# A change to a kernel

A Trainium2 kernel in raw Bass. Each change is traced through the code before it is run; then its result is given, and at the end why.

## The inputs

From the reference program:

~~~python
kernel_name = 'mk_gnn_preln_d1_gnn_r8_e85c33'
_drawn_inputs = setup_inputs
def setup_inputs(seed: int=0):
    np.random.seed(seed)
    _w = jnp.asarray
    def _rec_inputs():
        import jax
        import jax.numpy as jnp
        _gk = jax.random.key(seed)
        x = -6.415e-05 + 1 * jax.random.normal(jax.random.fold_in(_gk, 1), (1250, 1024), jnp.float32)
        src = jax.random.randint(jax.random.fold_in(_gk, 2), (20000,), 0, 1250, jnp.int32)
        dst = jax.random.randint(jax.random.fold_in(_gk, 3), (20000,), 0, 1250, jnp.int32)
        _o = jnp.argsort(dst, stable=True)
        src = src[_o]
        dst = dst[_o]
        edge_type_8 = jax.random.randint(jax.random.fold_in(_gk, 12), (20000,), 0, 8, jnp.int32)
        return (x, src, dst, edge_type_8)
    x, src, dst, edge_type_8 = _rec_inputs()
    def _L0_gnn_setup():
        import jax, jax.numpy as jnp
        import numpy as np
        N, D, R, E = (1250, 1024, 8, 10000)
        def _rgcn(x, edge_index, edge_type, weight, root, bias):
            src, dst = (edge_index[0], edge_index[1])
            msgs = x[src]
            out = x @ root + bias
            n = x.shape[0]
            for r in range(weight.shape[0]):
                mask = (edge_type == r).astype(x.dtype)
                sums = jax.ops.segment_sum(msgs * mask[:, None], dst, num_segments=n)
                cnt = jax.ops.segment_sum(mask, dst, num_segments=n)
                mean = sums / jnp.maximum(cnt, 1.0)[:, None]
                out = out + mean @ weight[r]
            return out
        key = jax.random.key(seed)
        ks = jax.random.split(key, 8)
        s = 1.0 / np.sqrt(D)
        x = jax.random.normal(ks[0], (N, D), dtype=jnp.float32)
        edge_index = jax.random.randint(ks[1], (2, E), 0, N, dtype=jnp.int64)
        edge_type = jax.random.randint(ks[2], (E,), 0, R, dtype=jnp.int64)
        weight = jax.random.normal(ks[3], (R, D, D), dtype=jnp.float32) * s
        root = jax.random.normal(ks[4], (D, D), dtype=jnp.float32) * s
        bias = jnp.zeros((D,), dtype=jnp.float32)
        w_gate = jax.random.normal(ks[5], (2 * D, D), dtype=jnp.float32) * (1.0 / np.sqrt(2 * D))
        b_gate = jnp.zeros((D,), dtype=jnp.float32)
        return {'x': x, 'edge_index': edge_index, 'edge_type': edge_type, 'weight': weight, 'root': root, 'bias': bias, 'w_gate': w_gate, 'b_gate': b_gate}
    _L0_gnn_all = _L0_gnn_setup()
    _L0_gnn_in = {k: v for k, v in _L0_gnn_all.items() if k in ('weight', 'root', 'bias', 'w_gate', 'b_gate')}
    del _L0_gnn_all
    return {'x': x, 'src': src, 'dst': dst, 'edge_type_8': edge_type_8, 'L0_gnn_weight': _L0_gnn_in['weight'], 'L0_gnn_root': _L0_gnn_in['root'], 'L0_gnn_bias': _L0_gnn_in['bias'], 'L0_gnn_w_gate': _L0_gnn_in['w_gate'], 'L0_gnn_b_gate': _L0_gnn_in['b_gate']}
def setup_inputs(seed=0):
    import zlib
    import numpy as np
    out = dict(_drawn_inputs(seed))
    spreads = {'L0_gnn_bias': (0.0, 0.1), 'L0_gnn_b_gate': (0.0, 0.1)}
    factors = {}
    for name, (base, spread) in spreads.items():
        noise = np.random.default_rng([zlib.crc32(name.encode()), seed]).standard_normal(out[name].shape)
        drawn = base * np.exp(spread * noise) if base else spread * noise
        out[name] = jnp.asarray(drawn.astype(out[name].dtype))
    for name, factor in factors.items():
        out[name] = (out[name] * factor).astype(out[name].dtype)
    return out
~~~

## The kernel

This version passes the check below. Parts that the changes do not touch are left out, as marked.

~~~python
from contextlib import ExitStack
import concourse.bass as bass
from concourse import mybir
F32 = mybir.dt.float32
F16 = mybir.dt.float16
BF16 = mybir.dt.bfloat16
F8 = mybir.dt.float8e4
I32 = mybir.dt.int32
U16 = mybir.dt.uint16
ALU = mybir.AluOpType
ACT = mybir.ActivationFunctionType
AX = mybir.AxisListType
P = 128
# ... lines 14 to 16 left out
def gated_rgcn_preln(nc, x, src, dst, edge_type, weight, root, bias, w_gate, b_gate, out):
    N, D = x.shape
# ... lines 19 to 22 left out
    DT = 125
    NJ = N // DT
# ... lines 25 to 29 left out
    HT = 5
    KH = 4
# ... lines 32 to 35 left out
    NS = len(SWEEPS)
    SPAN = [(r0 * NJ, r1 * NJ) for r0, r1 in SWEEPS]
    assert EP * EC == E and NJ * DT == N and 2 * NG + E // P + NS * (RING - 1) <= TMAX - RING and TMAX % RING == 0
    assert len(LT) == NJ and D == 2 * KH * P and R == 8 and NJ == 2 * HT
# ... lines 40 to 45 left out
    GEMMS = [f"rel{r}" for r in range(R)] + ["root", "gate_h", "gate_u"]
    NW = len(GEMMS)
    W_ROOT, W_GH, W_GU = GEMMS.index("root"), GEMMS.index("gate_h"), GEMMS.index("gate_u")
# ... lines 49 to 52 left out
    FIRST = [2 * NJ * w if w <= PLAIN else 2 * NJ * PLAIN + PH * HT * (w - PLAIN) for w in range(NW)]
# ... lines 54 to 56 left out
    def w_of(n):
        return max(w for w in range(NW) if FIRST[w] <= n)
    def unit(w, p, i):
        return FIRST[w] + p * HT + i
    def phase_end(w, p):
        return FIRST[w] + (p + 1) * HT
    A11, A12, S2, S3, S1, S4, A21, A22 = range(8)
    LHS = [A11, A12, S2, S3, S1, S4, A22]
    OUT_PH = [1, 4, 5, 6]
    OUT_AT = {1: (0, 0), 4: (1, 1), 5: (0, 1), 6: (1, 0)}
    def out_no(n):
# ... lines 68 to 72 left out
        p, i = divmod(n - FIRST[w], HT)
        return 2 * NJ * w + OUT_PH.index(p) * HT + i if p in OUT_AT else None
    def out_place(o):
# ... lines 76 to 79 left out
        k, i = divmod(q, HT)
        a, c = OUT_AT[OUT_PH[k]]
        return w, a * HT + i, c
    NO = 2 * NJ * (W_GH + 1)
# ... lines 84 to 87 left out
    for n in range(NU):
        w = w_of(n)
        p = (n - FIRST[w]) // HT
        if w < PLAIN or (w in (W_ROOT, W_GH) and p in (1, 5, 6)):
# ... lines 92 to 110 left out
    NCU = 4
    SCALE_U = {FIRST[W_GH] + 8 + 3 * j: j for j in range(NJ)}
    SPLIT_U = {n + 1: SCALE_U[n] for n in SCALE_U}
    TANH_U = {n + 2: SCALE_U[n] for n in SCALE_U}
    TURN_U = {n + 5: SCALE_U[n] for n in SCALE_U}
    CLOSED_U = {n + 4: SCALE_U[n] for n in SCALE_U}
    assert len(SCALE_U) == NJ and STEP_END[-1] + 4 <= min(SCALE_U) and max(TURN_U) + 2 < NU
    assert all(n + 1 >= phase_end(W_GH, 1 if j < HT else 3) for n, j in TURN_U.items())
    assert all(n + 3 <= FIRST[W_GU] + 2 * j for n, j in TURN_U.items())
# ... lines 120 to 122 left out
    S_AT = {41 + 3 * i: i for i in range(HT)}
    S_HIGH_AT = {42 + 3 * i: i for i in range(HT)}
    S_LOW_AT = {43 + 3 * i: i for i in range(HT)}
# ... lines 126 to 134 left out
    y_rows = [nc.dram_tensor(f"y_rows{i}", [(r1 - r0) * N, 2 * D], F16).ap() for i, (r0, r1) in enumerate(SWEEPS)]
    table_rows = nc.dram_tensor("table_rows", [P * TMAX, 1], I32).ap()
# ... lines 137 to 143 left out
    for w in range(PLAIN + 1, NW):
# ... lines 145 to 159 left out
    for w in range(PLAIN, NW):
# ... lines 161 to 170 left out
    for w in range(1, NW):
# ... lines 172 to 184 left out
    with ctx:
        def sb(name, shape, dt):
            return ctx.enter_context(nc.sbuf_tensor(name, shape, dt))
        def sem(name):
            return ctx.enter_context(nc.semaphore(name))
        hT = sb("hT", [P, 8, 2, KH, HT * P], F16)
        W = sb("W", [P, NHOME - 1, KH * HC], F32)
        Q = sb("Q", [P, HT, HC], F32)
        yhl = sb("yhl", [P, 4, 2, HC], F16)
        peek_out = sb("peek_out", [P, D], BF16)
        early = sb("early", [P, 10 * D], F32)
        edges = sb("edges", [P, TMAX, 2], I32)
        table_i = sb("table_i", [P, TMAX], I32)
        tb = sb("tb", [P, NG], F32)
        ident = sb("ident", [P, P], F32)
        ident_h = sb("ident_h", [P, P], F16)
        ones_f = sb("ones_f", [P, P], F32)
        ones_bf = sb("ones_bf", [P, P], BF16)
        before = sb("before", [P, P], BF16)
        groups = sb("groups", [NG, NG + NS], BF16)
        ones_h = sb("ones_h", [P, 2], F16)
        iota_d = sb("iota_d", [P, DT], F16)
        iota_g = sb("iota_g", [P, NG], F32)
        pair = sb("pair", [P, RING, 2], I32)
        onehot = sb("onehot", [P, RING, P], F16)
        bounds = sb("bounds", [P, NG + 1], I32)
        turns = sb("turns", [P, NS + 1], I32)
        turn_f = sb("turn_f", [P, 4, NS + 1], F32)
        tstart = sb("tstart", [P, NG], F32)
        ntile = sb("ntile", [NG, 4], F32)
        ltile = sb("ltile", [NG, P], BF16)
        warm = sb("warm", [P, 1], F32)
        held = sb("held", [P, LAG * NS], F32)
        stats = sb("stats", [P, 2, 2, 6], F32)
        mv = sb("mv", [P, 2, 2], F32)
        sd = sb("sd", [P, 2, 4], F32)
        inv = sb("inv", [P, 4], F32)
        wsum = sb("wsum", [P, NW, 8], F32)
        wtop = sb("wtop", [P, 2], F32)
        wspread = sb("wspread", [P, P], F32)
        wexp = sb("wexp", [P, 4], I32)
        wneg = sb("wneg", [P, 1], F32)
        wsc = sb("wsc", [P, NW + 1, 3], I32)
        urow = sb("urow", [P, 2], F32)
        uexp = sb("uexp", [P, 4], I32)
        usc = sb("usc", [P, NJ, 2], I32)
        zsc = sb("zsc", [P, NJ], F32)
        ps = ctx.enter_context(nc.psum_tensor("ps", [P, 8, 512], F32))
        homes = [W[:, i, :] for i in range(NHOME - 1)] + [early[:, 0:2 * D]]
        Wh = [a.bitcast(F16).rearrange("p (v k n) -> p v k n", v=2, k=KH) for a in homes]
        Wv = [a.bitcast(F16).rearrange("p (v m) -> p v m", v=2) for a in homes]
        C = early[:, 0:D].rearrange("p (b n) -> p b n", b=2)
        V = hT[:, A21, :, :, :].rearrange("p v k n -> p (v k n)").bitcast(F32).rearrange("p (i n) -> p i n", i=HT)
        yf = yhl[:, :, :, :].rearrange("p b v n -> p b (v n)").bitcast(F32)
        xbuf = early[:, 2 * D:4 * D].rearrange("p (b n) -> p b n", b=2)
        hbuf = early[:, 4 * D:6 * D].rearrange("p (b n) -> p b n", b=2)
        hilo = early[:, 6 * D:8 * D].bitcast(F16).rearrange("p (b n) -> p b n", b=2)
        sbuf_s = early[:, 6 * D:8 * D].rearrange("p (m k n) -> p m k n", m=4, k=KH)
        G = early[:, D:6 * D].bitcast(F16).rearrange("p (b n) -> p b n", b=RING)
        ub = early[:, 6 * D:9 * D].rearrange("p (b n) -> p b n", b=3)
        brow = early[:, 9 * D:10 * D]
        brow_gate = early[:, 0:D]
        uhl = [G[:, b, :] for b in (0, 1)]
        root_in = [G[:, b, :].bitcast(F32) for b in (2, 3)]
        cu = [ub[:, (NS * NJ - 3 + b) % 3, :] for b in range(3)] + [G[:, 4, :].bitcast(F32)]
        qflat = Q[:, :, :].rearrange("p i n -> p (i n)")
        src_i, dst_i, typ_i = (qflat[0:EP, b * EC:(b + 1) * EC].bitcast(I32) for b in range(3))
        src_f, dst_f, typ_f, grp, later_sweep, pos, hi_t, at_f = (qflat[0:EP, b * EC:(b + 1) * EC] for b in range(3, 11))
        SCAN = NG * EC
        sflat = hT[:, S2:S4 + 1, :, :, :].rearrange("p m v k n -> p (m v k n)").bitcast(F32)
        scan = sflat[0:EP, 0:SCAN // 2].bitcast(BF16)
        scan3 = scan.rearrange("p (g c) -> p g c", g=NG)
        pos3 = sflat[0:EP, 0:SCAN // 2].bitcast(U16).rearrange("p (g c) -> p g c", g=NG)
        hot = sflat[0:EP, SCAN // 2:SCAN // 2 + SCAN // 4].bitcast(F8)
        hot3 = hot.rearrange("p (g c) -> p g c", g=NG)
        assert 11 * EC <= HT * HC and SCAN // 2 + SCAN // 4 <= 4 * 2 * KH * HT * P // 2
        at_i = table_i[0:EP, 0:EC]
        eflat = edges[:, :, :].rearrange("p t b -> p (t b)")
        key, packed = eflat[:, 0:EC].bitcast(F32), eflat[:, EC:2 * EC]
        idx, dcol = pair[:, :, 0:1], pair[:, :, 1:2].bitcast(F32)
        NZ = 5
        flat = hT[:, 4:8, :, :, :].rearrange("p m v k n -> p (m v k n)").bitcast(F32)
        spare = [LAND[W_GU][3]] + [i for i in range(NHOME - 1) if i not in MAT[W_GU] and i not in LAND[W_GU]]
        fin = ([flat[:, i * D:(i + 1) * D] for i in range(10)] + [qflat[:, i * D:(i + 1) * D] for i in range(2)]
               + [early[:, i * D:(i + 1) * D] for i in range(2, 6)]
               + [W[:, i, c * D:(c + 1) * D] for i in spare for c in range(2)]
               + [yf[:, 2 * c:2 * c + 2, :].rearrange("p b n -> p (b n)") for c in range(2)])
        assert len(spare) == 3
        zh_in, h_in, x_in, t_in = ([fin[i] for i in at] for at in (
            (5, 6, 9, 16, 20), (0, 2, 4, 17, 21), (1, 3, 7, 18, 22), (10, 11, 8, 19, 23)))
        s = {n: sem(n) for n in (
            "consts0", "consts", "x_loaded0", "x_loaded1", "edges_loaded", "brow_loaded",
            "var_ready", "sd_ready", "scale_ready", "h_ready", "hi_ready", "lo_ready", "hs_stored0", "hs_stored1",
            "lnT_hi", "lnT_lo", "hT_hi", "hT_lo", "dve_step", "pool_step", "s_added", "s_high", "s_low", "pad_clear",
            *(f"w_landed{q}" for q in range(4)), "peeked", "peeked_first", "wtop_ready", "wall_ready", "wscale_ready",
            "w_hi", "w_lo", "t_ready",
            "factors_ready", "scan_ready", "totals_done", "ltile_ready", "bounds_done", "bounds_ready", "ranked", "pos_ready",
            "table_clear", "table_filled", *(f"scattered{b}" for b in range(SQ)), "table_loaded", "table_ready",
# ... lines 283 to 289 stand in the diff
            return wsc[:, NW if w == 0 and half else w, c:c + 1].bitcast(F32)
        def scale_no(w, half):
            return half + 1 if w == 0 else w + 2
        def quadrant(w, q):
            k0, n0 = (q % 2) * HC, (q // 2) * HC
            if w in REL:
                a = weight[REL[w], k0:k0 + HC, n0:n0 + HC]
            elif w == W_ROOT:
                a = root[k0:k0 + HC, n0:n0 + HC]
            elif w == W_GH:
                a = w_gate[D + k0:D + k0 + HC, n0:n0 + HC]
            else:
                a = w_gate[k0:k0 + HC, n0:n0 + HC]
            return a.rearrange("(k p) n -> p k n", p=P)
        def halves(n0, rows):
            return [(n0, 0, 112), (n0 + 112, 112, rows - 112)]
        def cols(i):
            return slice(i * P, (i + 1) * P)
        @block.sync
        def _(sp):
            def load_x(i):
                n0, rows = LT[i]
                if i >= 2:
                    sp.wait_ge(s["h_ready"], i - 1)
                sp.dma_start(xbuf[0:rows, i % 2, :], x[n0:n0 + rows, :]).then_inc(s[f"x_loaded{i % 2}"], 16)
            def store_h(i):
                n0, rows = LT[i]
                sp.wait_ge(s["h_ready"], i + 1)
                sp.dma_start(hs_rows[n0:n0 + rows, :], hbuf[0:rows, i % 2, :]).then_inc(s[f"hs_stored{i % 2}"], 16)
            def load_brow(to, b):
                sp.dma_start(to, b.unsqueeze(0).to_broadcast([P, D])).then_inc(s["brow_loaded"], 16)
            def land(w, q):
                sp.dma_start(homes[LAND[w][q]].rearrange("p (k n) -> p k n", k=KH), quadrant(w, q)).then_inc(
                    s[f"w_landed{q}"], 16)
            def store(o):
                w, j, c = out_place(o)
                n0, rows = LT[j]
                b = o % 4
                sp.wait_ge(s[YDONE], o + 1)
                if w in REL:
                    i = next(i for i in range(NS) if REL[w] < SWEEPS[i][1])
                    m0 = (REL[w] - SWEEPS[i][0]) * N + n0
                    sp.dma_start(y_rows[i][m0:m0 + rows, c * D:(c + 1) * D].rearrange("n (v m) -> n v m", v=2),
                                 yhl[0:rows, b, :, :]).then_inc(s[f"y_stored{b}"], 16)
                else:
                    to = root_rows if w == W_ROOT else zh_rows
                    sp.dma_start(to[n0:n0 + rows, c * HC:(c + 1) * HC], yf[0:rows, b, :]).then_inc(s[f"y_stored{b}"], 16)
            def load_u(k):
# ... lines 338 to 343 left out
            def store_u(k):
                sweep, j = STEPS[k]
                sp.wait_ge(s["u_added"], SPAN[sweep][0] + (j + 1) * (SWEEPS[sweep][1] - SWEEPS[sweep][0]))
                for n0, p0, rows in halves(*DTL[j]):
                    sp.dma_start(u_rows[n0:n0 + rows, :], ub[p0:p0 + rows, k % 3, :]).then_inc(s[f"u_stored{k % 3}"], 16)
            def store_closed(j):
                b = j % NCU
                sp.wait_ge(s["tanh_ready"], j + 1)
                for n0, p0, rows in halves(*DTL[j]):
                    sp.dma_start(u_rows[n0:n0 + rows, :], cu[b][p0:p0 + rows, :]).then_inc(s[f"cu_stored{b}"], 16)
            def load_part(j, part):
                b = j % NZ
                to, of = {"zh": (zh_in, zh_rows), "h": (h_in, hs_rows), "x": (x_in, x), "t": (t_in, u_rows)}[part]
                if part == "t":
                    sp.wait_ge(s[f"cu_stored{j % NCU}"], 32 * (j // NCU + 1))
# ... lines 359 to 376 left out
            for n in range(NU):
# ... lines 378 to 385 left out
                for to, q in LAND_AT.get(n, ()):
# ... lines 387 to 390 left out
                    elif to == 2:
                        sp.wait_ge(s["gemm_done"], FIRST[1])
                    elif to == 3 and q < 2:
                        sp.wait_ge(s["gemm_done"], FIRST[2])
# ... lines 395 to 397 left out
                if PLAIN <= w <= W_GH:
# ... lines 399 to 401 left out
                    if r == 15:
                        sp.wait_ge(s["gemm_done"], phase_end(w, 2))
# ... lines 404 to 415 left out
                if n == FIRST[W_GU]:
                    sp.wait_ge(s["gemm_done"], FIRST[W_GU])
# ... lines 418 to 437 left out
                if n == FIRST[W_GU] - 4:
                    sp.wait_ge(s["gemm_done"], phase_end(W_GH, 5))
# ... lines 440 to 443 left out
                    sp.wait_ge(s[YDONE], out_no(unit(W_GH, 5, HT - 1)) + 1)
# ... lines 445 to 464 left out
        def _(pool):
# ... lines 466 to 497 left out
            pool.memset(hT[:, A21:A22 + 1, :, :, (HT - 1) * P + PAD:HT * P], 0.0).then_inc(s["pad_clear"], 1)
# ... lines 499 to 535 left out
            def columns(t, b, rows):
                pool.wait_ge(s["tile_ready"], t + 1)
                pool.reg_alu(last_row, last_row, rows - 1, ALU.min)
                pool.tensor_copy(pair[:, b, :], eflat[:, bass.ds(t * 2, 2)]).then_inc(s["idx_ready"], 1)
# ... lines 540 to 581 left out
            def load_sum(j):
                k = len(STEPS) - NJ + j
                pool.wait_ge(s[f"u_stored{k % 3}"], 32 * u_stores(k))
                for n0, p0, rows in halves(*DTL[j]):
                    pool.dma_start(cu[j % NCU][p0:p0 + rows, :], u_rows[n0:n0 + rows, :]).then_inc(s[f"cu_loaded{j % NCU}"], 16)
# ... lines 587 to 589 left out
            pool.wait_ge(s["u_added"], NG)
            for b in range(3):
                pool.wait_ge(s[f"u_stored{(len(STEPS) - 3 + b) % 3}"], 32 * u_stores(len(STEPS) - 3 + b))
            for j in range(NCU):
# ... lines 594 to 598 left out
            for j in range(NJ):
                u = cu[j % NCU][0:DT, :]
                pool.wait_ge(s[f"cu_loaded{j % NCU}"], 32 * (j // NCU + 1))
                pool.wait_ge(s[f"root_loaded{j % 2}"], 32 * (j // 2 + 1))
                pool.tensor_tensor(u, u, root_in[j % 2][0:DT, :], ALU.add).then_inc(s["u_rooted"], 1)
                if j + 2 < NJ:
                    pool.wait_ge(s["u_rooted"], j + 1)
                    load_root(j + 2)
                if j >= 2 and j + 2 < NJ:
                    pool.wait_ge(s[f"cu_stored{(j - 2) % NCU}"], 32 * ((j - 2) // NCU + 1))
                    load_sum(j + 2)
        @block.scalar
        def _(act):
            peeks = [0]
            def peek(w, q):
                act.wait_ge(s[f"w_landed{q}"], 16 * (w + 1))
                for half in range(2):
                    if peeks[0]:
                        act.wait_ge(s["peeked"], peeks[0])
                    peeks[0] += 1
                    nc.scalar.activation(peek_out[:, :], homes[LAND[w][q]][:, half * D:(half + 1) * D], ACT.Abs,
                                         accum_out=wsum[:, w, 2 * q + half:2 * q + half + 1]).then_inc(s["peeked"], 1)
            def high_weights(w, c):
# ... lines 622 to 635 left out
                elif w == 1:
                    act.wait_ge(s["gemm_done"], 2 * NJ - 3)
                elif w <= PLAIN and c < 2:
                    act.wait_ge(s["gemm_done"], FIRST[w - 1] + NJ)
                elif c < 2:
                    act.wait_ge(s["gemm_done"], phase_end(w - 1, 4 + c))
                elif c == 2:
                    act.wait_ge(s["gemm_done"], FIRST[w])
                elif w == PLAIN:
                    act.wait_ge(s["gemm_done"], (FIRST[w], phase_end(w, 0), phase_end(w, 1), phase_end(w, 3))[c - 3])
                elif c == 4:
                    act.wait_ge(s["w_lo"], conv_no(w, 3) + 1)
                else:
                    act.wait_ge(s["gemm_done"], phase_end(w, {3: 0, 5: 1, 6: 3}[c]))
                at = LAND[w][c if is_plain(w) else SOURCE[c]]
                nc.scalar.activation(Wv[MAT[w][c]][:, 0, :], homes[at], ACT.Copy, scale=wscale(w, 0, c // 2)).then_inc(s["w_hi"], 1)
            def norm(i):
                rows, b = LT[i][1], i % 2
                act.wait_ge(s["var_ready"], i + 1)
                nc.scalar.activation(sd[0:rows, b, 0:1], sd[0:rows, b, 3:4], ACT.Sqrt).then_inc(s["sd_ready"], 1)
                act.wait_ge(s["scale_ready"], i + 1)
                if i >= 2:
                    act.wait_ge(s["lo_ready"], i - 1)
                    act.wait_ge(s[f"hs_stored{b}"], 16 * (i // 2))
                nc.scalar.activation(hbuf[0:rows, b, :], xbuf[0:rows, b, :], ACT.Relu, bias=sd[0:rows, b, 2:3],
                                     scale=sd[0:rows, b, 1:2]).then_inc(s["h_ready"], 1)
                act.wait_ge(s["h_ready"], i + 1)
                if i >= 2:
                    act.wait_ge(s["lnT_lo"], i - 1)
                nc.scalar.activation(hilo[0:rows, b, 0:D], hbuf[0:rows, b, :], ACT.Copy).then_inc(s["hi_ready"], 1)
            def turn_out(i):
                rows = LT[i][1]
                m, n0 = (A11, i * P) if i < HT else (A21, (i - HT) * P)
                act.wait_ge(s["lnT_hi"], i + 1)
                nc.scalar.activation(hT[:, m:m + 2, 0, :, n0:n0 + rows],
                                     ps[:, 4, :].bitcast(F16).rearrange("p (m k n) -> p m k n", m=2, n=P)[:, :, :, 0:rows],
                                     ACT.Copy).then_inc(s["hT_hi"], 1)
            def high_sums(i):
                act.wait_ge(s["s_added"], i + 1)
                act.wait_ge(s["pos_ready"], SQ)
                nc.scalar.activation(hT[:, S2:S4 + 1, 0, :, cols(i)], sbuf_s, ACT.Copy).then_inc(s["s_high"], 1)
            def finish(n):
                w = w_of(n)
                if w not in REL:
                    return
                p, i = divmod(n - FIRST[w], HT)
                o = out_no(n)
                if w < PLAIN:
                    j = out_place(o)[1]
                    rows = LT[j][1]
                    act.wait_ge(s["gemm_done"], n + 1)
                    if o >= 4:
                        act.wait_ge(s[f"y_stored{o % 4}"], 16 * (o // 4))
                    nc.scalar.activation(yhl[0:rows, o % 4, 0, :], ps[0:rows, n % 4, :], ACT.Copy,
                                         scale=2.0 ** -Y_BITS).then_inc(s["y_hi"], 1)
                elif p == 0:
                    act.wait_ge(s["gemm_done"], n + 1)
                    nc.scalar.activation(Q[:, i, :], ps[:, n % 4, :], ACT.Copy, scale=2.0 ** -Y_BITS).then_inc(s[COPIED], 1)
                elif o is not None:
# ... lines 695 to 700 stand in the diff
                    act.wait_ge(s["uT_a"], j - 1)
                    act.wait_ge(s["uT_b"], j - 1)
                nc.scalar.activation(uhl[j % 2][0:DT, 0:D], cu[j % NCU][0:DT, :], ACT.Copy,
                                     scale=usc[0:DT, j, 0:1].bitcast(F32)).then_inc(s["u_hi"], 1)
            def tanh_u(j):
                act.wait_ge(s["u_lo"], j + 1)
                u = cu[j % NCU][0:DT, :]
                nc.scalar.activation(u, u, ACT.Tanh).then_inc(s["tanh_ready"], 1)
# ... lines 709 to 719 stand in the diff
            peek(0, 0)
            turn_out(0)
            high_weights(0, 0)
            high_weights(0, 1)
            norm(1)
            peek(0, 2)
            turn_out(1)
            high_weights(0, 2)
            high_weights(0, 3)
            norm(2)
            for n in range(NU):
                if n in NORM_AT:
                    norm(NORM_AT[n])
                if n in TURN_AT:
                    turn_out(TURN_AT[n])
                if n - 1 in TURN_U:
                    u_out(TURN_U[n - 1])
                finish(n)
                if n in S_HIGH_AT:
                    high_sums(S_HIGH_AT[n])
                for w, q in PEEKS.get(n, ()):
# ... lines 741 to 746 stand in the diff
                    u_high(SPLIT_U[n])
        @block.vector
        def _(dve):
            steps = [0]
            def step(ins):
                steps[0] += 1
                ins.then_inc(s["dve_step"], 1)
                dve.wait_ge(s["dve_step"], steps[0])
            def stats_of(i):
                rows, b = LT[i][1], i % 2
                dve.wait_ge(s[f"x_loaded{b}"], 16 * (i // 2 + 1))
                if i >= 2:
                    dve.wait_ge(s["h_ready"], i - 1)
                nc.vector.bn_stats(stats[0:rows, b, 0, :], xbuf[0:rows, b, 0:512])
                step(nc.vector.bn_stats(stats[0:rows, b, 1, :], xbuf[0:rows, b, 512:1024]))
                step(nc.vector.bn_aggr(mv[0:rows, b, :], stats[0:rows, b, :, :].rearrange("p a f -> p (a f)")))
                nc.vector.tensor_scalar(sd[0:rows, b, 3:4], mv[0:rows, b, 1:2], 1e-5, 2.0 ** (-2 * H_BITS),
                                        ALU.add, ALU.mult).then_inc(s["var_ready"], 1)
                dve.wait_ge(s["sd_ready"], i + 1)
                step(nc.vector.reciprocal(sd[0:rows, b, 1:2], sd[0:rows, b, 0:1]))
                nc.vector.scalar_tensor_tensor(out=sd[0:rows, b, 2:3], in0=mv[0:rows, b, 0:1], scalar=-1.0,
                                               in1=sd[0:rows, b, 1:2], op0=ALU.mult,
                                               op1=ALU.mult).then_inc(s["scale_ready"], 1)
            def turn_out(i):
                rows = LT[i][1]
                m, n0 = (A11, i * P) if i < HT else (A21, (i - HT) * P)
                dve.wait_ge(s["lnT_lo"], i + 1)
                nc.vector.tensor_copy(hT[:, m:m + 2, 1, :, n0:n0 + rows],
                                      ps[:, 5, :].bitcast(F16).rearrange("p (m k n) -> p m k n", m=2, n=P)[:, :, :, 0:rows]).then_inc(
                                          s["hT_lo"], 1)
            def add_sums(i):
                def h(m, v):
                    return hT[:, m, v, :, cols(i)]
                a2, a3, a1, a4 = (sbuf_s[:, m, :, :] for m in range(4))
                if i == 0:
                    dve.wait_ge(s["pad_clear"], 1)
                    dve.wait_ge(s["hT_hi"], NJ)
                    dve.wait_ge(s["lnT_lo"], NJ)
                else:
                    dve.wait_ge(s["s_low"], i)
                step(nc.vector.tensor_tensor(a4, h(A21, 0), h(A21, 1), ALU.add))
                nc.vector.tensor_tensor(a1, h(A22, 0), a4, ALU.add).then_inc(s["dve_step"], 1)
                steps[0] += 1
                step(nc.vector.tensor_tensor(a3, h(A11, 0), a4, ALU.subtract))
                nc.vector.tensor_tensor(a1, a1, h(A22, 1), ALU.add).then_inc(s["dve_step"], 1)
                steps[0] += 1
                step(nc.vector.tensor_tensor(a3, a3, h(A11, 1), ALU.add))
                step(nc.vector.tensor_tensor(a2, a1, h(A11, 0), ALU.subtract))
                step(nc.vector.tensor_tensor(a2, a2, h(A11, 1), ALU.subtract))
                step(nc.vector.tensor_tensor(a4, h(A12, 0), a2, ALU.subtract))
                nc.vector.tensor_tensor(a4, a4, h(A12, 1), ALU.add).then_inc(s["s_added"], 1)
            def low_sums(i):
                dve.wait_ge(s["s_high"], i + 1)
                nc.vector.tensor_tensor(hT[:, S2:S4 + 1, 1, :, cols(i)], sbuf_s, hT[:, S2:S4 + 1, 0, :, cols(i)],
# ... lines 801 to 825 left out
            def weight_top(w, half=1):
                if w == 0:
                    dve.wait_ge(s["peeked"], 2 + 2 * half)
                    dve.wait_ge(s["peeked_first"], 2 + 2 * half)
                    step(nc.vector.tensor_reduce(wtop[:, 0:1], wsum[:, 0, 4 * half:4 * half + 4], AX.X, ALU.max))
                else:
                    dve.wait_ge(s["peeked"], 4 + 8 * w)
                    step(nc.vector.tensor_reduce(wtop[:, 0:1], wsum[:, w, :], AX.X, ALU.max))
                nc.vector.tensor_scalar(wspread[:, :], ones_f[:, :], wtop[:, 0:1], None, ALU.mult).then_inc(s["wtop_ready"], 1)
            def first_peek(q):
                dve.wait_ge(s[f"w_landed{q}"], 16)
                for half in range(2):
                    nc.vector.tensor_reduce(wsum[:, 0, 2 * q + half:2 * q + half + 1], homes[LAND[0][q]][:, half * D:(half + 1) * D],
                                            AX.X, ALU.max, apply_absolute_value=True).then_inc(s["peeked_first"], 1)
            def weight_scale(w, half=0):
                dve.wait_ge(s["wall_ready"], scale_no(w, half))
                step(nc.vector.tensor_reduce(wtop[:, 1:2], ps[:, 7, 0:P], AX.X, ALU.max))
                step(nc.vector.tensor_scalar(wexp[:, 3:4], wtop[:, 1:2].bitcast(I32), 23, None, ALU.logical_shift_right))
# ... lines 844 to 848 left out
                nc.vector.tensor_scalar(wsc[:, NW if w == 0 and half else w, :], wexp[:, 0:3], 23, None, ALU.arith_shift_left).then_inc(s["wscale_ready"], 1)
# ... lines 850 to 855 left out
            def sum_quadrants(w, c):
                b11, b21, b12, b22 = (homes[LAND[w][q]] for q in range(4))
                if c == 0:
                    dve.wait_ge(s["w_landed2"], 16 * (w + 1))
                    dve.wait_ge(s["w_landed3"], 16 * (w + 1))
                    dve.wait_ge(s["peeked"], 4 + 8 * w)
# ... lines 862 to 867 left out
            def tile_counts():
                dve.wait_ge(s["totals_done"], 1)
                step(nc.vector.tensor_scalar(ntile[:, 0:1], ps[0:NG, 7, 0:1], (P - 1) / 2, 1.0 / P, ALU.add, ALU.mult))
# ... lines 871 to 874 left out
            def group_bounds():
                dve.wait_ge(s["bounds_done"], 1)
                step(nc.vector.memset(turn_f[:, :, :], 0.0))
                step(nc.vector.tensor_scalar(turn_f[:, 0, 0:NS], ps[:, 7, NG:NG + NS], (RING - 1) / 2, 1.0 / RING, ALU.add, ALU.mult))
# ... lines 879 to 884 left out
                for i in range(NS):
                    a, b = SPAN[i]
                    step(nc.vector.tensor_scalar(tstart[:, a:b], ps[:, 7, a:b], turn_f[:, 3, i:i + 1], None, ALU.add))
# ... lines 888 to 890 left out
                nc.vector.tensor_tensor(tb[0:EP, :], ps[0:EP, 7, P:P + NG], tstart[0:EP, :], ALU.add).then_inc(s["bounds_ready"], 1)
# ... lines 892 to 901 left out
            def positions(b):
# ... lines 903 to 908 left out
                step(nc.vector.tensor_reduce(pos[:, q], pos3[:, :, q].rearrange("p g c -> p c g"), AX.X, ALU.add))
# ... lines 910 to 916 left out
            def table():
                dve.wait_ge(s["table_loaded"], 16)
                step(nc.vector.tensor_scalar(edges[:, :, 0], table_i[:, :], 7, None, ALU.logical_shift_right))
# ... lines 920 to 929 left out
            def finish_plain():
                while plain:
# ... lines 932 to 935 left out
                    nc.vector.scalar_tensor_tensor(out=yhl[0:rows, o % 4, 1, :], in0=ps[0:rows, m % 4, :], scalar=2.0 ** -Y_BITS,
                                                   in1=yhl[0:rows, o % 4, 0, :], op0=ALU.mult,
                                                   op1=ALU.subtract).then_inc(s[YDONE], 1)
            def finish(n):
                w = w_of(n)
                finish_plain()
                p, i = divmod(n - FIRST[w], HT)
                part = ps[:, n % 4, :]
# ... lines 944 to 966 left out
                if p == 0:
                    if w not in REL:
                        dve.wait_ge(s["gemm_done"], n + 1)
# ... lines 970 to 972 left out
                if p == 1 and w in REL:
                    dve.wait_ge(s[COPIED], FREED[n - HT][1])
                elif p in (1, 3, 4, 5):
                    dve.wait_ge(s[EVAC], FREED[n - HT][1])
                dve.wait_ge(s["gemm_done"], n + 1)
# ... lines 978 to 991 left out
                        scaled(to, scale, of)
                        scaled(Q[:, i, :], c, Q[:, i, :]).then_inc(s[EVAC], 1)
                    else:
                        scaled(to, scale, of).then_inc(s[EVAC], 1)
                finish_later()
                if w in REL and o is not None:
                    later.append(o)
            def prepare_tile(j):
                step(nc.vector.tensor_scalar(zsc[0:DT, j:j + 1], usc[0:DT, j, 1:2].bitcast(F32), wscale(W_GU, 1)[0:DT],
                                             2.0 ** H_BITS, ALU.mult, ALU.mult))
                zh, h, xx, t = (a[j % NZ][0:DT, :] for a in (zh_in, h_in, x_in, t_in))
                dve.wait_ge(s[f"z_loaded{j % NZ}"], 128 * (j // NZ + 1))
                nc.vector.scalar_tensor_tensor(out=xx, in0=h, scalar=2.0 ** -H_BITS, in1=xx, op0=ALU.mult,
                                               op1=ALU.add).then_inc(s["dve_step"], 1)
                steps[0] += 1
                step(nc.vector.scalar_tensor_tensor(out=t, in0=h, scalar=-2.0 ** -H_BITS, in1=t, op0=ALU.mult, op1=ALU.add))
                step(nc.vector.tensor_tensor(zh, zh, t, ALU.mult))
                step(nc.vector.tensor_tensor(xx, zh, xx, ALU.add))
            def finish_tile(n):
                j, half = ORDER_U[n - FIRST[W_GU]]
                c = slice(half * HC, (half + 1) * HC)
                dve.wait_ge(s["gemm_done"], n + 1)
                nc.vector.scalar_tensor_tensor(out=zh_in[j % NZ][0:DT, c], in0=ps[0:DT, n % 4, :], scalar=zsc[0:DT, j:j + 1],
                                               in1=t_in[j % NZ][0:DT, c], op0=ALU.mult, op1=ALU.mult).then_inc(s[EVAC], 1)
                dve.wait_ge(s[EVAC], FREED[n][1])
                nc.vector.tensor_tensor(zh_in[j % NZ][0:DT, c], zh_in[j % NZ][0:DT, c], x_in[j % NZ][0:DT, c],
                                        ALU.add).then_inc(s["res_ready"], 1)
            def add_group(g):
                sweep, j, r = group(g)
                k = sweep * NJ + j
                b = k % 3
                if r == SWEEPS[sweep][0]:
                    if sweep:
                        dve.wait_ge(s[f"u_loaded{b}"], 32 * u_loads(k))
                    elif k >= 3:
                        dve.wait_ge(s[f"u_stored{b}"], 32 * (k // 3))
                end = dve.value_load(bounds[0:1, g + 1:g + 2], min_val=2, max_val=TMAX)
                dve.wait_ge(s["onehot_free"], end + RING)
                step(nc.vector.tensor_scalar(inv[0:DT, 0:1], ps[0:DT, 6, 0:1], 1.0, wscale(W_OF[r], 2)[0:DT], ALU.max, ALU.mult))
                step(nc.vector.reciprocal(inv[0:DT, 1:2], inv[0:DT, 0:1]))
                if r == 0:
                    step(nc.vector.tensor_scalar(inv[0:DT, 2:3], ps[0:DT, 6, 0:1], 1.0, wscale(0, 2, 1)[0:DT], ALU.max, ALU.mult))
                    step(nc.vector.reciprocal(inv[0:DT, 3:4], inv[0:DT, 2:3]))
                sums = ps[0:DT, 4:6, :].rearrange("p b n -> p (b n)")
                if r == 0:
                    step(nc.vector.tensor_scalar(ub[0:DT, b, 0:HC], ps[0:DT, 4, :], inv[0:DT, 1:2], None, ALU.mult))
                    nc.vector.tensor_scalar(ub[0:DT, b, HC:D], ps[0:DT, 5, :], inv[0:DT, 3:4], None, ALU.mult).then_inc(s["u_added"], 1)
                else:
# ... lines 1040 to 1049 stand in the diff
                nc.vector.tensor_scalar(usc[0:DT, j, :], uexp[0:DT, 0:2], 23, None, ALU.arith_shift_left).then_inc(s["us_ready"], 1)
            def u_low(j):
                dve.wait_ge(s["u_hi"], j + 1)
# ... lines 1053 to 1066 stand in the diff
            first_peek(1)
            dve.wait_ge(s["consts"], NCONST)
            weight_top(0, 0)
            weight_scale(0, 0)
            turn_out(0)
            stats_of(1)
            low_weights(0, 0)
            low_weights(0, 1)
            first_peek(3)
            weight_top(0, 1)
            turn_out(1)
            weight_scale(0, 1)
            stats_of(2)
            low_weights(0, 2)
            low_weights(0, 3)
            for n in range(NU):
                if n in NORM_AT:
                    stats_of(NORM_AT[n])
                if n in TURN_AT:
# ... lines 1086 to 1093 stand in the diff
                    if n == FIRST[W_GU]:
                        finish_later()
                    if ORDER_U[n - FIRST[W_GU]][1] == 0:
                        prepare_tile(ORDER_U[n - FIRST[W_GU]][0])
                    finish_tile(n)
                for g in REST.get(n, ()):
                    add_group(g)
                if n in S_AT:
                    add_sums(S_AT[n])
                if n in S_LOW_AT:
                    low_sums(S_LOW_AT[n])
                for b in SCAN_AT.get(n, ()):
                    scan_part(b)
                if n == TOTALS_AT + 1:
                    tile_counts()
                if n == BOUNDS_AT + 1:
                    group_bounds()
                if n == TABLE_AT:
                    table()
                for w, c in QSUMS.get(n, ()):
                    sum_quadrants(w, c)
                if n in TOPS:
                    weight_top(TOPS[n])
                if n - 3 in TOPS:
                    weight_scale(TOPS[n - 3])
                for w, c in LOWS.get(n, ()):
                    low_weights(w, c)
                if n in POSITIONS_AT:
                    positions(POSITIONS_AT[n])
                if n in SCALE_U:
                    row_scale(SCALE_U[n])
                if n in SPLIT_U:
                    u_low(SPLIT_U[n])
        @block.tensor
        def _(pe):
            seen = set()
            def turn_h(i):
                rows = LT[i][1]
                for v, bank, ready, turned, freed in ((0, 4, "hi_ready", "lnT_hi", "hT_hi"), (1, 5, "lo_ready", "lnT_lo", "hT_lo")):
                    pe.wait_ge(s[ready], i + 1)
                    if i >= 1:
                        pe.wait_ge(s[freed], i)
                    half = ps[:, bank, :].bitcast(F16)
                    for k in range(2 * KH):
                        last = nc.tensor.transpose(half[:, k * P:k * P + rows],
                                                   hilo[0:rows, i % 2, v * D + k * P:v * D + (k + 1) * P], ident_h[0:rows, 0:rows])
                    last.then_inc(s[turned], 1)
            def weight_max(w, half=0):
                pe.wait_ge(s["wtop_ready"], scale_no(w, half))
                nc.tensor.matmul(ps[:, 7, 0:P], wspread[:, :], ident[:, :], start=True, stop=True).then_inc(s["wall_ready"], 1)
            def totals():
                pe.wait_ge(s["scan_ready"], SN)
                pe.wait_ge(s["wscale_ready"], scale_no(1, 0))
                nc.tensor.matmul(ps[0:EP, 7, P:P + NG], before[0:EP, 0:EP], scan3[:, :, EC - 1], start=True, stop=True)
                nc.tensor.matmul(ps[0:NG, 7, 0:1], scan3[:, :, EC - 1], ones_bf[0:EP, 0:1], start=True,
                                 stop=True).then_inc(s["totals_done"], 1)
            def group_sums():
                pe.wait_ge(s["ltile_ready"], 1)
                nc.tensor.matmul(ps[:, 7, 0:NG + NS], ltile[:, :], groups[:, :], start=True, stop=True).then_inc(s["bounds_done"], 1)
            def sum_tile(t, first):
# ... lines 1154 to 1157 left out
                for half in range(2):
                    for part in range(2):
                        nc.tensor.matmul(ps[0:DT, 4 + half, :], hot_t,
                                         rows[:, bass.ds(ring_slot * (2 * D) + (half * D + part * HC), HC)],
                                         start=first and part == 0, stop=True, skip_group_check=True)
                nc.tensor.matmul(ps[0:DT, 6, 0:2], hot_t, ones_h[:, :], start=first, stop=True,
                                 skip_group_check=True).then_inc(s["onehot_free"], 1)
            def sum_first(g):
                t0 = pe.value_load(bounds[0:1, g:g + 1], min_val=0, max_val=TMAX - RING)
                if g:
                    pe.wait_ge(s["u_added"], g)
# ... lines 1169 to 1176 left out
            def turn_u(j, half):
                pe.wait_ge(s["u_lo"], j + 1)
                if j == 0:
                    pe.wait_ge(s["u_added"], NG)
                else:
                    pe.wait_ge(s["uT_b_out" if half else "uT_a_out"], j)
                o = ps[:, 4 + half, :].bitcast(F16)
# ... lines 1184 to 1189 left out
                last.then_inc(s["uT_b" if half else "uT_a"], 1)
            def product(n, m, n0, rows, w, c, k, first, stop):
                for v_h, v_w in ((0, 0), (0, 1), (1, 0)):
                    last = nc.tensor.matmul(ps[0:rows, n % 4, :], hT[:, m, v_h, k, n0:n0 + rows], Wh[MAT[w][c]][:, v_w, k, :],
                                            start=(first and v_h + v_w == 0), stop=(stop and v_h == 1))
                return last
            def half_tile(n):
                w = w_of(n)
                if w < PLAIN:
                    j, half = ORDER[w][n - FIRST[w]]
                    rows, n0 = LT[j][1], (j % HT) * P
                    m = A11 if j < HT else A21
# ... lines 1202 to 1204 left out
                else:
                    j, half = ORDER_U[n - FIRST[w]]
                    rows, n0 = DT, (j % HT) * DT
                    m = A11 if j < HT else S2
                    pe.wait_ge(s["uT_a_out"], j + 1)
                    pe.wait_ge(s["uT_b_out"], j + 1)
# ... lines 1211 to 1220 left out
                last.then_inc(s["gemm_done"], 1)
            def winograd(n):
                w = w_of(n)
                p, i = divmod(n - FIRST[w], HT)
# ... lines 1225 to 1230 left out
                last.then_inc(s["gemm_done"], 1)
# ... lines 1232 to 1234 left out
            for n in range(NU):
# ... lines 1236 to 1254 left out
                if n in TURN_U:
                    turn_u(TURN_U[n], 0)
                if n - 1 in TURN_U:
                    turn_u(TURN_U[n - 1], 1)
# ... lines 1259 to 1275 left out
~~~

## The check

Each version is built for the chip and then run in the instruction-level simulator with its race detector on. The run must end, and the outputs must be finite and agree with the reference within bounds. A version can fail by a data race, a semaphore race, a deadlock, NaN or inf, wrong values, a read of memory that it has not written, or a refusal by the build. The simulator fills memory that was never written with NaN and refuses most reads of bytes that still belong to an earlier tile.

## Change 1, to the kernel above

~~~diff
--- before.py
+++ after.py
@@ -283,7 +283,7 @@
             "gemm_done", COPIED, EVAC, YDONE, "y_hi", *(f"y_stored{b}" for b in range(4)),
             "ring_clear", "idx_ready", *(f"gathered{b}" for b in range(RING)), "onehot_free", "tile_ready",
             *(f"u_loaded{b}" for b in range(3)), *(f"u_stored{b}" for b in range(3)),
-            "u_added", *(f"cu_loaded{b}" for b in range(4)), *(f"cu_stored{b}" for b in range(4)), "root_loaded0", "root_loaded1", "u_rooted", "us_ready", "u_hi", "u_lo", "tanh_ready", "uT_a", "uT_b", "uT_a_out", "uT_b_out",
+            "u_added", *(f"cu_loaded{b}" for b in range(4)), *(f"cu_stored{b}" for b in range(4)), "root_loaded0", "root_loaded1", "u_rooted", "u_summed", "us_ready", "u_hi", "u_lo", "tanh_ready", "uT_a", "uT_b", "uT_a_out", "uT_b_out",
             *(f"z_loaded{b}" for b in range(NZ)), "res_ready", *(f"out_stored{b}" for b in range(NZ)))}
         block = ctx.enter_context(nc.Block())
         def wscale(w, c, half=0):
@@ -695,6 +695,11 @@
                     act.wait_ge(s[EVAC], FREED[n][1])
                     act.wait_ge(s[f"y_stored{o % 4}"], 16 * (o // 4))
                     nc.scalar.activation(yhl[:, o % 4, 0, :], C[:, o % 2, :], ACT.Copy).then_inc(s["y_hi"], 1)
+            def u_size(j):
+                act.wait_ge(s["u_rooted"], j + 1)
+                act.wait_ge(s["peeked"], 2 + 8 * NW) if j == 0 else act.wait_ge(s["u_summed"], j)
+                nc.scalar.activation(peek_out[0:DT, :], cu[j % NCU][0:DT, :], ACT.Abs,
+                                     accum_out=urow[0:DT, j % 2:j % 2 + 1]).then_inc(s["u_summed"], 1)
             def u_high(j):
                 act.wait_ge(s["us_ready"], j + 1)
                 if j >= 2:
@@ -709,11 +714,12 @@
             def u_out(j):
                 n0 = (j % HT) * DT
                 m = A11 if j < HT else S2
-                act.wait_ge(s["uT_a"], j + 1)
                 act.wait_ge(s["gemm_done"], phase_end(W_GH, 1 if j < HT else 3))
-                nc.scalar.activation(hT[:, m, :, :, n0:n0 + DT],
-                                     ps[:, 4, :].bitcast(F16).rearrange("p (v k n) -> p v k n", v=2, n=P)[:, :, :, 0:DT],
-                                     ACT.Copy).then_inc(s["uT_a_out"], 1)
+                for bank, turned, out_of in ((4, "uT_a", "uT_a_out"), (5, "uT_b", "uT_b_out")):
+                    act.wait_ge(s[turned], j + 1)
+                    nc.scalar.activation(hT[:, m + bank - 4, :, :, n0:n0 + DT],
+                                         ps[:, bank, :].bitcast(F16).rearrange("p (v k n) -> p v k n", v=2, n=P)[:, :, :, 0:DT],
+                                         ACT.Copy).then_inc(s[out_of], 1)
             act.wait_ge(s["consts0"], 3)
             nc.scalar.activation(warm[:, :], ones_f[:, 0:1], ACT.Sqrt)
             norm(0)
@@ -741,6 +747,8 @@
                     peek(w, q)
                 for w, c in HIGHS.get(n, ()):
                     high_weights(w, c)
+                if n in SCALE_U:
+                    u_size(SCALE_U[n])
                 if n in TANH_U:
                     tanh_u(TANH_U[n])
                 if n in SPLIT_U:
@@ -1040,10 +1048,8 @@
                     nc.vector.scalar_tensor_tensor(out=ub[0:DT, b, :], in0=sums, scalar=inv[0:DT, 1:2], in1=ub[0:DT, b, :],
                                                    op0=ALU.mult, op1=ALU.add).then_inc(s["u_added"], 1)
             def row_scale(j):
-                u = cu[j % NCU][0:DT, :]
-                dve.wait_ge(s["u_rooted"], j + 1)
-                step(nc.vector.tensor_reduce(urow[0:DT, 0:1], u, AX.X, ALU.max, apply_absolute_value=True))
-                step(nc.vector.tensor_scalar(uexp[0:DT, 3:4], urow[0:DT, 0:1].bitcast(I32), 23, None, ALU.logical_shift_right))
+                dve.wait_ge(s["u_summed"], j + 1)
+                step(nc.vector.tensor_scalar(uexp[0:DT, 3:4], urow[0:DT, j % 2:j % 2 + 1].bitcast(I32), 23, None, ALU.logical_shift_right))
                 step(nc.vector.tensor_scalar(uexp[0:DT, 2:3], uexp[0:DT, 3:4], -1.0, 2.0 * 127 + 14, ALU.mult, ALU.add))
                 step(nc.vector.tensor_scalar(uexp[0:DT, 0:1], uexp[0:DT, 2:3], 254.0, 1.0, ALU.min, ALU.max))
                 step(nc.vector.tensor_scalar(uexp[0:DT, 1:2], uexp[0:DT, 0:1], -1.0, 254.0, ALU.mult, ALU.add))
@@ -1053,14 +1059,6 @@
                 nc.vector.scalar_tensor_tensor(out=uhl[j % 2][0:DT, D:2 * D], in0=cu[j % NCU][0:DT, :],
                                                scalar=usc[0:DT, j, 0:1].bitcast(F32), in1=uhl[j % 2][0:DT, 0:D], op0=ALU.mult,
                                                op1=ALU.subtract).then_inc(s["u_lo"], 1)
-            def u_out(j):
-                n0 = (j % HT) * DT
-                m = A12 if j < HT else S3
-                dve.wait_ge(s["uT_b"], j + 1)
-                dve.wait_ge(s["gemm_done"], phase_end(W_GH, 1 if j < HT else 3))
-                nc.vector.tensor_copy(hT[:, m, :, :, n0:n0 + DT],
-                                      ps[:, 5, :].bitcast(F16).rearrange("p (v k n) -> p v k n", v=2, n=P)[:, :, :, 0:DT]).then_inc(
-                                          s["uT_b_out"], 1)
             step(nc.vector.memset(wexp[:, :], 0))
             step(nc.vector.tensor_scalar(wexp[:, 0:1], wexp[:, 1:2], 23, None, ALU.logical_shift_right))
             stats_of(0)
@@ -1086,8 +1084,6 @@
                     turn_out(TURN_AT[n])
                 if n == KEYS_AT:
                     edge_keys()
-                if n - 2 in TURN_U:
-                    u_out(TURN_U[n - 2])
                 if n < FIRST[W_GU]:
                     finish(n)
                 else:
~~~

### Trace

1. The diff, hunk by hunk.
   - Semaphore list: adds `u_summed`.
   - ACT: new `u_size(j)`. It waits on `u_rooted`, then on `peeked` (j = 0) or `u_summed` (j > 0). It reads `cu[j % NCU]`, writes `peek_out[0:DT]` and `urow[0:DT, j % 2]`, and increments `u_summed`.
   - ACT `u_out`: now evacuates PSUM banks 4 and 5 into hT slots m and m+1, incrementing `uT_a_out` and `uT_b_out`.
   - ACT loop: calls `u_size` at `SCALE_U`, before `tanh_u` and `u_high`.
   - DVE `row_scale`: loses its max reduction and its `u_rooted` wait, and reads `urow[.., j % 2]` after `u_summed`.
   - DVE `u_out` and its call at `n - 2 in TURN_U` are removed.

2. The new name. `s` is built from the list, so `s["u_summed"]` exists. Its only increment is in `u_size`. Its waiters are `u_size` itself (value j) and `row_scale` (value j+1). After call j the value is j+1, so the counts agree for j = 0 to 9.

3. Evacuation of bank 5 on ACT. The removed DVE copy wrote A12 (1) for j < 5 and S3 (3) otherwise, from `ps[:, 5, :]`. The new copy writes `m + bank - 4`: for bank 5 and j = 0, m = A11 = 0, giving slot 1; for j = 7, m = S2 = 2, giving slot 3. The destinations match. The wait `uT_b >= j+1` remains inside the loop, and the `gemm_done` wait at `phase_end(W_GH, 1 or 3)` now precedes both copies. PE waits on `uT_b_out >= j` before refilling bank 5, and `half_tile` waits on both out-semaphores. ScalarE may read PSUM at any dtype, so the copy is legal. Each copy carries its own completion increment, so the handoff closes.

4. Does the move make a queue cycle? With B = FIRST[W_GH], `TURN_U` for j is B+13+3j, and ACT calls `u_out(j)` at B+14+3j. PE issues `turn_u(j,0)` at B+13+3j and `turn_u(j,1)` at B+14+3j. The turns need `u_lo >= j+1` and the previous `uT_*_out`. ACT's matching `u_high(j)` is at B+9+3j, earlier in its queue. `u_out(j)` at j = 0 falls at B+14, the iteration in which `u_size(2)` comes later. No mutual wait appears here on the printed lines.

5. Scale values. The row's absolute sum replaces the absolute maximum in the exponent. The scale puts the sum near 2^14 to 2^15, so every scaled element is no larger than that and stays inside fp16. For 1024 roughly Gaussian values the sum is about 200 times the maximum, leaving the largest scaled elements near 100. The high part keeps 11 bits and the low part holds the remainder, still well above fp16's smallest step. `usc[..,1]` is derived from the same exponent, so the inverse agrees. No numerical loss of consequence follows.

6. `urow` and `peek_out` reuse. `urow` is [P, 2] and j % 2 picks a column. `u_size(2)` at B+14 overwrites the column that `row_scale(0)` read. ACT issued `u_high(0)` at B+9 after `us_ready >= 1`, and that increment ends `row_scale(0)`, so the overwrite is ordered. Consecutive writes of `peek_out` are ordered by `u_summed >= j`. At j = 0 the earlier writer of `peek_out` is the last `peek`, which is why `peeked` is awaited.

7. The value of that first wait: `act.wait_ge(s["peeked"], 2 + 8 * NW) if j == 0`. GEMMS holds 8 relations plus root, gate_h and gate_u, so NW = 11 and the wait asks for 90. Can `peeked` reach 90? Its increments are in ACT's `peek(w, q)`: two halves, one increment each. For w = 0 ACT calls `peek(0, 0)` and `peek(0, 2)`, giving 4. Quadrants 1 and 3 are handled by DVE's `first_peek`, which increments `peeked_first` instead. For w >= 1, four quadrants times two halves give 8.

8. Cross-check with the waiters. `weight_top(0, half)` waits for 2 + 2*half, that is 2 then 4. `weight_top(w)` and `sum_quadrants` wait for 4 + 8w: 12 at w = 1, 44 at w = 5, and 84 at w = 10. These are exactly the running totals from step 7. The total over all eleven weights is 4 + 8*10 = 84.

9. Could six further increments come from somewhere? The contents of `PEEKS` are left out. A peek of w = 11 would index past `wsum` [P, NW, 8], and its wait `16*(w+1)` would have no landing in `GEMMS`. Repeated peeks of earlier weights would break the 4 + 8w totals on which `weight_top` relies to know that weight w is complete. No other printed instruction increments `peeked`. So 84 is the final value and 90 exceeds it by 6.

10. Following it through: ACT reaches n = B+8, calls `u_size(0)`, and blocks in its own queue on `peeked >= 90`. Every `peek` is issued by ACT itself, so nothing behind the blocked wait can help either. `u_summed` stays 0, DVE stops in `row_scale(0)`, `u_hi`, `u_lo` and `tanh_ready` never rise, and PE gets no further than `turn_u(0, 0)`. The closing stores never issue.

11. Remaining place: the accumulator output of `u_size` has the same operand form as `peek`, with a [DT, 1] fp32 SBUF destination, and is legal for ScalarE. `cu` is read by `u_size` before `tanh_u` overwrites it; `tanh_u` waits on `u_lo`, which follows `us_ready` and hence `u_summed`, so that read is ordered.

12. Weighing: the copies, column reuse and scaling all close. The wait for 90 on a semaphore that ends at 84 is met on every schedule, before any of the new reductions runs. The forecast is a hang of ScalarE at the first `u_size`, with the other engines stopping behind it. The residual doubt is the unprinted `PEEKS` map.

Verdict before the run: it deadlocks (chance of passing: 5 in 100).

### Result

The version deadlocked.

~~~text
DeadlockException: Deadlock detected!
simulate(): machine quiescent with 39 timeline(s) still parked — deadlock:
  core 0 I-22124: parked on SemWait { wait: SyncWait { sync_type: semaphore, id: 155, ant_name: Some("y_done"), wait_mode: sem_ge_imm, wait_value: Some(185), wait_reg: None }, receive_overhead_ns: 29 }
  core 0 I-2592: parked on SemWait { wait: SyncWait { sync_type: semaphore, id: 181, ant_name: Some("cu_stored0"), wait_mode: sem_ge_imm, wait_value: Some(32), wait_reg: None }, receive_overhead_ns: 8 }
  core 0 I-3720: parked on SemWait { wait: SyncWait { sync_type: semaphore, id: 128, ant_name: Some("peeked"), w
~~~

## Trying a fix

Steps 7 to 10 found it: `u_size(0)` asks `peeked` for 90, above its total of 84. The message, cut inside its `peeked` entry, fits: `cu_stored0` 32 needs `tanh_ready`, and `y_done` 185 is unit B+9's output, behind VectorE's blocked `row_scale(0)`.

~~~diff
--- before.py
+++ after.py
@@ -698,5 +698,5 @@
             def u_size(j):
                 act.wait_ge(s["u_rooted"], j + 1)
-                act.wait_ge(s["peeked"], 2 + 8 * NW) if j == 0 else act.wait_ge(s["u_summed"], j)
+                act.wait_ge(s["peeked"], peeks[0]) if j == 0 else act.wait_ge(s["u_summed"], j)
                 nc.scalar.activation(peek_out[0:DT, :], cu[j % NCU][0:DT, :], ACT.Abs,
                                      accum_out=urow[0:DT, j % 2:j % 2 + 1]).then_inc(s["u_summed"], 1)
~~~

`peeks[0]` counts the `peek` activations already issued on this queue, so the wait can be met and covers the last earlier write of `peek_out`; with every peek issued it is 84. The left-out `PEEKS` likely ends before B+8. A later peek would write `peek_out` without waiting on `u_summed`, a possible race. The moved copies and the new scale have yet to run, but their waits and arithmetic close, so a pass is likely. Chance of passing: 90 in 100.

The patched version failed with a data race.

~~~text
RaceCondition: Single-core race (core 0)
WRITE(peek_out) without proper synchronization with prior op WRITE(peek_out) which is Activation instruction #384, but this WRITE is only synchronized with Activation instructions through #383.
Prior Instruction I-3770 : ACT Activation wait:S[peeked]>=77 out=[dt.bfloat16@peek_out_set:[[1024, 128], [1, 1024]], dt.float32@wsum_set+81:[[88, 128], [1, 1]]] in=[dt.float32@W_set+3072:[[14336, 128], [1, 1024]], 0, 1, 0] func=ActivationFunctionType.Abs  update:S[peeked]++1
Current Instruction I-3780 : ACT Activation wait:S[u_summed]>=4 out=[dt.bfloat16@peek_out_set:[[1024, 125], [1, 1024]], dt.float32@urow_set:[[2, 125], [1, 1]]] in=[dt.float32@early_set+7168:[[10240, 125], [1, 1024]], 0, 1, 0] func=ActivationFunctionType.Abs  update:S[u_summed]++1
~~~

### A second try, on top of the first

The deadlock is gone, but the first patch fell short: it ordered only `u_size(0)` after the earlier peeks. I-3780 waits for `u_summed` >= 4, so it is `u_size(4)`. I-3770 writes `wsum` column 81 = 8 * 10 + 1, the second half of `peek(10, 0)`, the 78th peek. Had it been issued before `u_size(0)`, `peeks[0]` would have covered it, so W_GU's peeks fall among the reductions and step 6's last-peek premise is false; even 84 would have hung. Both activations write `peek_out`. `u_summed` >= 4 covers what ACT issued up to `u_size(3)`, and this peek came after it; the change's `u_size` brought in the second writer. Every `u_size` must therefore wait for the peeks issued before it, and every `peek` for the reductions issued before it: the reverse pair has the same gap.

~~~diff
--- before.py
+++ after.py
@@ -611,5 +611,8 @@
         def _(act):
             peeks = [0]
+            sized = [0]
             def peek(w, q):
+                if sized[0]:
+                    act.wait_ge(s["u_summed"], sized[0])
                 act.wait_ge(s[f"w_landed{q}"], 16 * (w + 1))
                 for half in range(2):
@@ -698,5 +701,8 @@
             def u_size(j):
                 act.wait_ge(s["u_rooted"], j + 1)
-                act.wait_ge(s["peeked"], peeks[0]) if j == 0 else act.wait_ge(s["u_summed"], j)
+                act.wait_ge(s["peeked"], peeks[0])
+                if j:
+                    act.wait_ge(s["u_summed"], j)
+                sized[0] = j + 1
                 nc.scalar.activation(peek_out[0:DT, :], cu[j % NCU][0:DT, :], ACT.Abs,
                                      accum_out=urow[0:DT, j % 2:j % 2 + 1]).then_inc(s["u_summed"], 1)
~~~

Both kinds of writer now wait for all earlier writers of `peek_out`, in either order. Each count is of activations already issued on the same queue, so neither wait can depend on work behind it, and later increments are ordered after the wait. `urow` columns stay ordered through `us_ready`. The remaining risk is a second fault in the reductions after j = 4 or the later copies, which the stopped run did not reach; a pass is likely. Chance of passing: 90 in 100.

The patched version passed the check.

The pass confirms the waits in both directions together; neither was tested alone, and the patched version was not run on a chip. It cures the fault and keeps the whole change. No printed line reads `peek_out`, so on the printed lines the order of its writes changes no result: the first patch removed the hang, and the second adds the order that the race detector asks for. The first try's guess that `PEEKS` "likely ends before B+8" was false. "The reverse pair has the same gap" is too broad: `u_high(j)` waits on `us_ready`, so a gap needs a peek between `u_size(j)` and `u_high(j)`, and `PEEKS` is left out.

## Why change 1 failed

A wait can be met only by increments that do not stand behind it in its own queue. Before the change, `peek` was the one printed writer of `peek_out`, and its own `peeked` waits kept those writes apart; `row_scale` took its maximum on VectorE and needed no scratch.

The second rule concerns a scratch with two writers. A wait orders only the work that the increments it counts come after, so off TensorE, wherever the two interleave, each writer needs a wait or an explicit drain that covers the other's last write as well as its own; such a wait is one for the other's count, or another wait that already follows that write, as `u_high(j)`'s wait on `us_ready` follows `u_size(j)`. Issue order on one engine was not enough for the check's race detector.

The Trainium skill's page "Debugging Trainium Hangs" lists unsatisfiable semaphore waits as a cause of hangs, so a chip would hang too (not run).

The trace in hindsight. The forecast was right, by a true cause. Steps 7 to 9 decided it. Step 6 is false where it lets `u_summed` order consecutive writes of `peek_out` and takes the last `peek` to come before the first reduction; the second run showed a peek between two reductions. Steps 9 and 12 have the full total right but are false where they take 84 as the value at which `peeked` ends: the blocked queue could not even get that far. Step 10's stop of PE by `turn_u(0, 0)` rests partly on left-out loop lines, and the shown part of the message does not name that call. The trace missed the race on `peek_out`. The moved copies, the `urow` columns and the summed scale all stay in the patched version.

To carry over. When a change adds a wait for the final count of an existing semaphore, total its increments call by call, including a first trip that sends part of its work to another engine's semaphore, compare with the thresholds other waiters already use, and check which increments are issued behind the wait. Where the change reuses a scratch buffer, order its old and new writers both ways wherever they can interleave and no other wait already orders them.
